# A change to a kernel

A Trainium2 kernel in Tile for eight cores. Each change is traced through the code before it is run; then its result is given, and at the end why.

## The inputs

From the reference program:

~~~python
kernel_name = 'mk_cond_resid_d4_seqx_r4_c06ce8'
~~~

The reference program's inputs, by name, type and shape, before any split over the cores:

~~~text
x: bfloat16 [32, 256, 256]
cond_1024: bfloat16 [32, 256]
L0_cond_W_z: bfloat16 [256, 256]
L0_cond_U_z: bfloat16 [256, 256]
L0_cond_C_z: bfloat16 [256, 256]
L0_cond_b_z: bfloat16 [256]
L0_cond_W_r: bfloat16 [256, 256]
L0_cond_U_r: bfloat16 [256, 256]
L0_cond_C_r: bfloat16 [256, 256]
L0_cond_b_r: bfloat16 [256]
L0_cond_W: bfloat16 [256, 256]
L0_cond_U: bfloat16 [256, 256]
L0_cond_C: bfloat16 [256, 256]
L0_cond_b: bfloat16 [256]
L1_cond_W: bfloat16 [256, 512]
L1_cond_b: bfloat16 [256]
L1_cond_alpha: bfloat16 [256]
L2_cond_W_f: bfloat16 [256, 256]
L2_cond_b_f: bfloat16 [256]
L2_cond_W_i: bfloat16 [256, 256]
L2_cond_b_i: bfloat16 [256]
L2_cond_W_h: bfloat16 [256, 256]
L2_cond_b_h: bfloat16 [256]
L3_cond_base_up: bfloat16 [256, 256]
L3_cond_base_down: bfloat16 [256, 256]
L3_cond_ln_gamma: bfloat16 [256]
L3_cond_ln_beta: bfloat16 [256]
L3_cond_W1: bfloat16 [256, 256]
L3_cond_bias1: bfloat16 [256]
L3_cond_W2: bfloat16 [256, 8192]
L3_cond_bias2: bfloat16 [8192]
~~~

## The kernel

This version passes the check below.

~~~python
from contextlib import ExitStack, nullcontext
from concourse import bass, mybir
from concourse.masks import make_identity
from concourse.replica_groups import CoreAddress, get_dma_mask_from_physical, logical_to_physical_core_id
AF = mybir.ActivationFunctionType
OP = mybir.AluOpType
BF = mybir.dt.bfloat16
F32 = mybir.dt.float32
NB, T, D = 4, 256, 256
EPS2 = 1e-8
RSQRT2 = 0.7071067811865476
NBT, NFT = 28, 12
NL1 = 4
def input_shard_spec():
    s = ("core_a", "core_b", "hbm")
    return {"x": (s, None, None), "L3_cond_W2": (None, s), "L3_cond_bias2": (s,)}
def kernel(tc, ins, outs):
    nc = tc.nc
    out = outs[0]
    V, S, G, PE = nc.vector, nc.scalar, nc.gpsimd, nc.tensor
    with tc.sbuf_pool(name="wp", bufs=1) as wp, tc.sbuf_pool(name="st", bufs=1) as st, tc.sbuf_pool(
        name="tp", bufs=2
    ) as tp, tc.psum_pool(name="pp", bufs=7) as pp, tc.psum_pool(name="pa", bufs=1) as pa:
        def ps(dt=F32):
            return pp.tile([128, 512 if dt is F32 else 1024], dt, name="ps", tag="ps")
        def ps2():
            return ps()[:].rearrange("p (b t) -> p b t", b=2)
        def tmp(name):
            return tp.tile([128, 2, T], BF, name=name, tag="b", bufs=NBT)
        def tmpf(name):
            return tp.tile([128, 2, T], F32, name=name, tag="f", bufs=NFT)
        acts = []
        def act(*a, **k):
            acts.append(S.activation(*a, **k))
        def act_copy(o, i):
            acts.append(S.copy(o, i))
        def loadw(name, eng, cols=D):
            t = wp.tile([128, 2, cols], BF, name="w_" + name)
            eng.dma_start(out=t[:], in_=ins[name].rearrange("(k p) c -> p k c", p=128))
            return t
        S.preload_act_table_set("sigmoid_and_others")
        warm = wp.tile([128, 512], BF, name="warm")
        V.memset(warm[:], 0.0)
        scratch = ps()
        for _ in range(12):
            PE.matmul(scratch[:], warm[:, 0:128], warm[:], start=True, stop=True)
        ident = wp.tile([128, 128], BF, name="ident")
        make_identity(nc, ident[:])
        rowsA = wp.tile([8, D], BF, name="rowsA")
        rowsB = wp.tile([128, D], BF, name="rowsB")
        G.memset(rowsB[:], 0.0)
        xin = wp.tile([128, NB, 2, D], BF, name="xin")
        def load_row(dst, i, name, eng):
            eng.dma_start(out=dst[i : i + 1, :], in_=ins[name].rearrange("(o d) -> o d", o=1))
        condall = wp.tile([32, D], BF, name="condall")
        for b in range(0, NB, 2):
            nc.sync.dma_start(out=xin[:, b : b + 2], in_=ins["x"][b : b + 2].rearrange("b (h p) d -> p b h d", p=128))
        pid = nc.sync.partition_id()
        nc.sync.dma_start(out=rowsA[0:4, :], in_=ins["cond_1024"][bass.ds(pid * NB, NB), :])
        Wz = loadw("L0_cond_W_z", nc.scalar)
        for i, n in enumerate(("L0_cond_b_z", "L0_cond_b_r", "L0_cond_b")):
            load_row(rowsA, 4 + i, n, nc.gpsimd)
        Wh = loadw("L0_cond_W", nc.scalar)
        Cz = loadw("L0_cond_C_z", nc.sync)
        Ch = loadw("L0_cond_C", nc.scalar)
        Wr = loadw("L0_cond_W_r", nc.sync)
        Cr = loadw("L0_cond_C_r", nc.scalar)
        Uz = loadw("L0_cond_U_z", nc.sync)
        Uh = loadw("L0_cond_U", nc.scalar)
        Ur = loadw("L0_cond_U_r", nc.sync)
        nc.gpsimd.dma_start(out=condall[:], in_=ins["cond_1024"][:, :])
        vecs = ["L1_cond_b", "L1_cond_alpha", "L2_cond_b_f", "L2_cond_b_i", "L2_cond_b_h", "L3_cond_ln_gamma",
                "L3_cond_ln_beta", "L3_cond_bias1"]
        for i, n in enumerate(vecs):
            load_row(rowsB, i, n, nc.sync)
        W1 = loadw("L3_cond_W1", nc.sync)
        L1W = loadw("L1_cond_W", nc.sync, 512)
        bias2 = wp.tile([128, 8], BF, name="bias2")
        nc.sync.dma_start(out=bias2[:], in_=ins["L3_cond_bias2"].rearrange("(m r) -> m r", r=8))
        W2 = loadw("L3_cond_W2", nc.sync, 1024)
        BD = loadw("L3_cond_base_down", nc.sync)
        BU = loadw("L3_cond_base_up", nc.sync)
        L2W = [loadw("L2_cond_" + n, nc.sync) for n in ("W_f", "W_i", "W_h")]
        vecT = wp.tile([128, 2, 16], F32, name="vecT")
        condT = wp.tile([128, 2, 4], BF, name="condT")
        BZ, BR, BH, B1, AL, BFG, BI, BHH, GA, BE, BB1 = 4, 5, 6, 8, 9, 10, 11, 12, 13, 14, 15
        def vec(i, e):
            return vecT[:, e, i : i + 1]
        def vectors(rows, n, at):
            p = ps(BF)
            for e in range(2):
                PE.transpose(p[:, e * 8 : e * 8 + n], rows[0:n, e * 128 : (e + 1) * 128], ident[0:n, 0:n])
            pv = p[:, 0:16].rearrange("p (e n) -> p e n", e=2)
            V.tensor_copy(vecT[:, :, at : at + n], pv[:, :, 0:n])
            if at == 0:
                V.tensor_copy(condT[:], pv[:, :, 0:4])
        xT = wp.tile([128, NB, 2, T], BF, name="xT")
        def xtrans(b):
            p = ps(BF)
            for e in range(2):
                for h in range(2):
                    PE.transpose(p[:, e * 256 + h * 128 : e * 256 + (h + 1) * 128], xin[:, b, h, e * 128 : (e + 1) * 128], ident[:])
            V.tensor_copy(xT[:, b], p[:, 0:512].rearrange("p (e t) -> p e t", e=2))
        v0 = wp.tile([128, 3, 2, 4], F32, name="v0")
        def cond0(m):
            C, bi = ((Cz, BZ), (Cr, BR), (Ch, BH))[m]
            pv = ps()
            for e in range(2):
                for k in range(2):
                    PE.matmul(pv[:, e * 4 : e * 4 + 4], C[:, k, e * 128 : (e + 1) * 128], condT[:, k], start=k == 0, stop=k == 1)
            for e in range(2):
                V.tensor_scalar(v0[:, m, e, :], pv[:, e * 4 : e * 4 + 4], vec(bi, e), None, op0=OP.add)
        xtrans(0)
        vectors(rowsA, 7, 0)
        cond0(0)
        cond0(2)
        xtrans(1)
        cond0(1)
        xtrans(2)
        xtrans(3)
        E2 = range(2)
        hbuf = [[st.tile([128, 2, 258], BF, name=f"h0_{b}_{i}") for i in range(2)] for b in range(NB)]
        for b in range(NB):
            for i in range(2):
                G.memset(hbuf[b][i][:, :, 0:1], 0.0)
        proj = [[None] * 3 for _ in range(NB)]
        rcur = [None] * NB
        hcur = [None] * NB
        flag = wp.tile([128, 2, NB], F32, name="flag")
        def sttile(name, b):
            return st.tile([128, 2, T], BF, name=f"{name}_{b}", tag=f"{name}_{b}")
        def one_minus(z):
            omz = tmpf("omz")
            G.tensor_scalar(omz[:], z[:], -1.0, 1.0, op0=OP.mult, op1=OP.add)
            return omz
        def scan_stage(z, hh, omz, hn):
            zhh = tmp("zhh")
            V.tensor_tensor(zhh[:], z[:], hh[:], op=OP.mult)
            for e in E2:
                V.tensor_tensor_scan(hn[:, e, 1:257], omz[:, e], zhh[:, e], 0.0, op0=OP.mult, op1=OP.add)
        def l0_first(b):
            got = {}
            for m, W, fn in ((0, Wz, AF.Sigmoid), (2, Wh, AF.Tanh), (1, Wr, AF.Sigmoid)):
                p = ps2()
                for e in E2:
                    for k in range(2):
                        PE.matmul(p[:, e], W[:, k, e * 128 : (e + 1) * 128], xT[:, b, k], start=k == 0, stop=k == 1)
                a = proj[b][m] = sttile(f"proj{m}", b)
                if m == 0:
                    dst = tmp("z")
                else:
                    dst = sttile("r" if m == 1 else "hh", b)
                got[m] = dst
                if m == 1:
                    for e in E2:
                        act(a[:, e], p[:, e], AF.Identity, bias=v0[:, m, e, b : b + 1])
                else:
                    V.tensor_tensor(a[:], p, v0[:, m, :, b : b + 1].to_broadcast([128, 2, T]), op=OP.add)
                act(dst[:], a[:], fn)
                if m == 0:
                    omz = one_minus(dst)
                if m == 2:
                    scan_stage(got[0], dst, omz, hbuf[b][0])
            rcur[b], hcur[b] = got[1], got[2]
            yield
        def gate_mm(b, m, U, rhs):
            p = ps2()
            PE.matmul(p, ident[:], proj[b][m][:], start=True, stop=False)
            for e in E2:
                for k in range(2):
                    PE.matmul(p[:, e], U[:, k, e * 128 : (e + 1) * 128], rhs[:, k, 0:T], start=False, stop=e == 1 and k == 1)
            return p
        def l0_iter(b, it, kind, last=False):
            hp = hbuf[b][(it + 1) % 2]
            hn = hbuf[b][it % 2]
            if kind == "F":
                act(rcur[b][:], gate_mm(b, 1, Ur, hp), AF.Sigmoid)
                yield
            rh, z = tmp("rh"), tmp("z")
            if kind != "Z":
                V.tensor_tensor(rh[:], rcur[b][:], hp[:, :, 0:T], op=OP.mult)
            act(z[:], gate_mm(b, 0, Uz, hp), AF.Sigmoid)
            omz = one_minus(z)
            yield
            if kind != "Z":
                act(hcur[b][:], gate_mm(b, 2, Uh, rh), AF.Tanh)
                yield
            scan_stage(z, hcur[b], omz, hn)
            yield
            if last:
                d = tmp("dif")
                G.tensor_tensor(d[:], hn[:, :, 1:257], hp[:, :, 1:257], op=OP.subtract)
                act(d[:], d[:], AF.Square, accum_out=flag[:, 0, b : b + 1])
        L1T = wp.tile([128, 4, D], BF, name="L1T")
        BUT = wp.tile([128, 2, D], BF, name="BUT")
        L2T = wp.tile([128, 3, 2, D], BF, name="L2T")
        leakd = wp.tile([128, 2, 128], mybir.dt.float16, name="leakd")
        leak = wp.tile([128, 2], F32, name="leak")
        lk = wp.tile([128, 2, 2], F32, name="lk")
        def wtrans(dst, src, cbs):
            p = ps(BF)
            for i, cb in enumerate(cbs):
                for o in range(2):
                    PE.transpose(p[:, i * 256 + o * 128 : i * 256 + (o + 1) * 128], src[:, o, cb * 128 : (cb + 1) * 128], ident[:])
            act_copy(dst, p[:, 0 : 256 * len(cbs)].rearrange("p (c o) -> p c o", o=256))
        def prep1():
            vectors(rowsB, 8, 8)
            wtrans(L1T[:], L1W, range(4))
            for e in range(2):
                V.tensor_scalar(leak[:, e : e + 1], vec(AL, e), -1.0, 1.0, op0=OP.mult, op1=OP.add)
                G.tensor_scalar(leakd[:, e], ident[:], leak[:, e : e + 1], None, op0=OP.mult)
                V.tensor_scalar(lk[:, e, 0:1], vec(AL, e), 0.0, 2.0, op0=OP.max, op1=OP.min)
                V.tensor_scalar(lk[:, e, 0:1], lk[:, e, 0:1], -1.0, 1.0, op0=OP.mult, op1=OP.add)
                V.tensor_scalar(lk[:, e, 1:2], lk[:, e, 0:1], -1.0, None, op0=OP.mult)
        def prep2():
            for m in range(3):
                wtrans(L2T[:, m], L2W[m], range(2))
            wtrans(BUT[:], BU, range(2))
        WD = st.tile([128, NB, 2, D], BF, name="WD")
        WU = st.tile([128, NB, 2, D], BF, name="WU")
        ad = {}
        def adapters_1():
            c4 = wp.tile([32, D], F32, name="c4")
            s4 = wp.tile([32, 8], F32, name="s4")
            rows2 = wp.tile([32, D], BF, name="rows2")
            V.tensor_reduce(s4[:, 0:1], condall[:], axis=mybir.AxisListType.X, op=OP.add)
            V.tensor_scalar(s4[:, 1:2], s4[:, 0:1], 1.0 / D, None, op0=OP.mult)
            V.tensor_scalar(c4[:], condall[:], s4[:, 1:2], None, op0=OP.subtract)
            sq = wp.tile([32, D], F32, name="sq")
            V.tensor_tensor(sq[:], c4[:], c4[:], op=OP.mult)
            V.tensor_reduce(s4[:, 2:3], sq[:], axis=mybir.AxisListType.X, op=OP.add)
            V.tensor_scalar(s4[:, 3:4], s4[:, 2:3], 1.0 / D, 1e-5, op0=OP.mult, op1=OP.add)
            G.memset(s4[:, 4:5], -0.5)
            G.tensor_tensor(s4[:, 5:6], s4[:, 3:4], s4[:, 4:5], op=OP.pow)
            V.tensor_scalar(rows2[:], c4[:], s4[:, 5:6], None, op0=OP.mult)
            p = ps(BF)
            for e in range(2):
                PE.transpose(p[:, e * 32 : e * 32 + 32], rows2[:, e * 128 : (e + 1) * 128], ident[0:32, 0:32])
            cT = wp.tile([128, 2, 32], BF, name="cT")
            for e in range(2):
                V.tensor_scalar(cT[:, e], p[:, e * 32 : e * 32 + 32], vec(GA, e), vec(BE, e), op0=OP.mult, op1=OP.add)
            p = ps()
            u = wp.tile([128, 2, 32], F32, name="u")
            er = wp.tile([128, 2, 32], F32, name="er")
            hT = wp.tile([128, 2, 32], BF, name="hT")
            for e in range(2):
                for k in range(2):
                    PE.matmul(p[:, e * 32 : e * 32 + 32], W1[:, k, e * 128 : (e + 1) * 128], cT[:, k], start=k == 0, stop=k == 1)
                V.tensor_scalar(u[:, e], p[:, e * 32 : e * 32 + 32], vec(BB1, e), None, op0=OP.add)
            act(er[:], u[:], AF.Erf, scale=RSQRT2)
            V.scalar_tensor_tensor(hT[:], er[:], 1.0, u[:], op0=OP.add, op1=OP.mult)
            ad["hT"] = hT
        wt = wp.tile([128, 8, 32], BF, name="wt")
        def adapters_2(cc):
            p = pa.tile([128, 512], F32, name="pa")
            W2v = W2[:].rearrange("p k (m r) -> p k m r", r=8)
            for r in range(8):
                for k in range(2):
                    PE.matmul(p[:, r * 32 : r * 32 + 32], W2v[:, k, :, r], ad["hT"][:, k], start=k == 0, stop=k == 1)
            snd = wp.tile([128, 8, 32], BF, name="snd")
            V.scalar_tensor_tensor(
                snd[:].rearrange("p s (b r) -> p r (s b)", r=8),
                p[:, 0:256].rearrange("p (r c) -> p r c", r=8),
                0.5,
                bias2[:].unsqueeze(2).to_broadcast([128, 8, 32]),
                op0=OP.mult,
                op1=OP.add,
            )
            cc.remote_dma_broadcast_einops(wt[:], snd[:], remote_sem=cc.sems[0], rearrange="R P S F -> S P R F")
            cc.wait_inc(cc.sems[0], 16, acquire=[wt[:]])
        def adapters_3():
            p = ps(BF)
            for g in range(8):
                PE.transpose(p[0:32, g * 128 : (g + 1) * 128], wt[:, g], ident[:])
            fac = wp.tile([32, 4, D], BF, name="fac")
            V.tensor_copy(fac[:], p[0:32, :].rearrange("p (q d) -> p q d", q=4))
            mask = wp.tile([32, NB], F32, name="mask")
            V.tensor_reduce(mask[:], ident[0:32, 0:32].rearrange("p (b r) -> p b r", r=8), axis=mybir.AxisListType.X, op=OP.add)
            ad["fac"], ad["mask"] = fac, mask
        def adapters_4(b):
            fac, mask = ad["fac"], ad["mask"]
            lm = tp.tile([32, 2, D], BF, name="lm")
            V.tensor_scalar(lm[:], fac[:, 1:3], mask[:, b : b + 1], None, op0=OP.mult)
            p = ps2()
            for e in range(2):
                PE.matmul(p[:, e], lm[:, 1, e * 128 : (e + 1) * 128], fac[:, 3], start=True, stop=True)
            V.tensor_tensor(WD[:, b], p, BD[:], op=OP.add)
            p = ps2()
            for e in range(2):
                PE.matmul(p[:, e], lm[:, 0, e * 128 : (e + 1) * 128], fac[:, 0], start=True, stop=True)
            V.tensor_tensor(WU[:, b], p, BUT[:], op=OP.add)
        x1 = [None] * NB
        x2 = [None] * NB
        pz1 = [None] * NB
        slope = [None] * NB
        last_step = [None] * NB
        hb1 = [[st.tile([128, 2, 258], BF, name=f"h1_{b}_{i}") for i in range(2)] for b in range(NB)]
        def add_bias(p, i, e):
            PE.matmul(p[:, e], rowsB[:, e * 128 : (e + 1) * 128], ident[:, i - 8 : i - 7].to_broadcast([128, T]), start=True, stop=False)
        def set_slope(b, y):
            sl = slope[b] = sttile("sl", b)
            act(sl[:], y, AF.Square)
            for e in E2:
                G.tensor_scalar(sl[:, e], sl[:, e], lk[:, e, 1:2], lk[:, e, 0:1], op0=OP.mult, op1=OP.add)
        def newton(b, i, gx, new_slope, last):
            hp = hb1[b][i % 2]
            hn = hb1[b][(i + 1) % 2]
            p = ps2()
            PE.matmul(p, ident[:], gx[:], start=True, stop=False)
            for e in E2:
                PE.matmul(p[:, e], leakd[:, e], hp[:, e, 1:257], start=False, stop=e == 1)
            y = tmp("y")
            act(y[:], p, AF.Tanh)
            yield
            if new_slope:
                set_slope(b, y[:])
            rho = tmp("rho")
            V.tensor_tensor(rho[:], y[:], hp[:, :, 2:258], op=OP.subtract)
            yield
            de = tmp("de")
            for e in E2:
                V.tensor_tensor_scan(de[:, e], slope[b][:, e], rho[:, e], 0.0, op0=OP.mult, op1=OP.add)
            V.tensor_tensor(hn[:, :, 2:258], hp[:, :, 2:258], de[:], op=OP.add)
            if last:
                last_step[b] = de
            yield
        def l1_first(b, h0):
            x1[b] = sttile("r", b)
            V.tensor_tensor(x1[b][:], xT[:, b], h0[:, :, 1:257], op=OP.add)
            for i in range(2):
                G.tensor_copy(hb1[b][i][:, :, 1], condT[:, :, b])
            p = ps2()
            for e in E2:
                add_bias(p, B1, e)
                for k in range(2):
                    PE.matmul(p[:, e], L1T[:, 2 + k, e * 128 : (e + 1) * 128], x1[b][:, k], start=False, stop=k == 1)
            yield
            pz1[b] = sttile("proj2", b)
            g = tmp("g")
            act(g[:], p, AF.Sigmoid)
            act_copy(pz1[b][:], p)
            yield
            gx = tmp("gx")
            V.tensor_tensor(gx[:], g[:], x1[b][:], op=OP.mult)
            act(hb1[b][0][:, :, 2:258], gx[:], AF.Tanh)
            yield
            yield from newton(b, 0, gx, True, False)
        def l1_iter(b, i, kind, last):
            hp = hb1[b][i % 2]
            if kind == "P":
                set_slope(b, hp[:, :, 2:258])
            p = ps2()
            PE.matmul(p, ident[:], pz1[b][:], start=True, stop=False)
            for e in E2:
                for k in range(2):
                    PE.matmul(p[:, e], L1T[:, k, e * 128 : (e + 1) * 128], hp[:, k, 1:257], start=False, stop=e == 1 and k == 1)
            g = tmp("g")
            act(g[:], p, AF.Sigmoid)
            yield
            gx = tmp("gx")
            V.tensor_tensor(gx[:], g[:], x1[b][:], op=OP.mult)
            yield
            yield from newton(b, i, gx, kind == "N", last)
        x3 = [None] * NB
        zer = wp.tile([128, T], BF, name="zer")
        V.memset(zer[:], 0.0)
        epsb = wp.tile([128, 1], F32, name="epsb")
        V.memset(epsb[:], EPS2)
        tri = wp.tile([128, T], BF, name="tri")
        G.memset(tri[:], 1.0)
        G.affine_select(out=tri[:], in_=tri[:], compare_op=OP.is_ge, fill=0.0, base=0, pattern=[[1, T]], channel_multiplier=-1)
        l2s = {}
        order = {}
        def l2_gates(b):
            h1 = hb1[b][NL1 % 2]
            x2[b] = sttile("proj0", b)
            V.tensor_tensor(x2[b][:], x1[b][:], h1[:, :, 2:258], op=OP.add)
            f, ig, sm = tmpf("fg"), tmpf("ig"), tmpf("sm")
            n = tmp("n")
            for m, dst, bi, fn in ((0, f, BFG, AF.Sigmoid), (1, ig, BI, AF.Sigmoid), (2, n, BHH, AF.Identity)):
                p = ps2()
                for e in E2:
                    add_bias(p, bi, e)
                    for k in range(2):
                        order["gates"] = PE.matmul(p[:, e], L2T[:, m, k, e * 128 : (e + 1) * 128], x2[b][:, k], start=False, stop=k == 1)
                with tc.issue_after(order["bar"].ins) if "bar" in order else nullcontext():
                    act(dst[:], p, fn)
                if m == 1:
                    G.tensor_tensor(sm[:], f[:], ig[:], op=OP.add)
            l2s[b] = (f, ig, n, sm)
        def l2_eps(b):
            f, ig, n, sm = l2s[b]
            t, fe = tmpf("t"), tmpf("fe")
            G.tensor_scalar(t[:], sm[:], EPS2, EPS2 * EPS2, op0=OP.mult, op1=OP.add)
            G.tensor_tensor(fe[:], f[:], t[:], op=OP.add)
            l2s[b] = (fe, ig, n, sm)
        def l2_ln(bs):
            with ExitStack() as stack:
                for i in acts[-24:]:
                    stack.enter_context(tc.issue_after(i.ins))
                pre = S.preload_act_table_set("natural_log_exp_and_others")
            with tc.issue_after(pre.ins):
                for b in bs:
                    ln = tmpf("ln")
                    act(ln[:], l2s[b][3][:], AF.Ln, bias=epsb[:])
                    l2_eps(b)
                    act(l2s[b][3][:], ln[:], AF.Exp, scale=-1.0)
            order["bar"] = acts[-1]
        def l2_scan(b):
            fn, ig, n, rc = l2s[b]
            V.tensor_tensor(fn[:], fn[:], rc[:], op=OP.mult)
            nw = tmp("nw")
            G.tensor_tensor(nw[:], ig[:], rc[:], op=OP.mult)
            V.tensor_tensor(nw[:], nw[:], n[:], op=OP.mult)
            sf, q = tmp("sf"), tmp("q")
            for e in E2:
                V.tensor_tensor_scan(sf[:, e, ::-1], fn[:, e, ::-1], zer[:], 1.0, op0=OP.mult, op1=OP.add)
            V.tensor_tensor(nw[:], nw[:], sf[:], op=OP.mult)
            p = ps(BF)
            for e in E2:
                for h in range(2):
                    PE.transpose(p[:, (e * 2 + h) * 128 : (e * 2 + h + 1) * 128], nw[:, e, h * 128 : (h + 1) * 128], ident[:])
            nwT = tp.tile([128, 2, 2, 128], BF, name="nwT", tag="b", bufs=NBT)
            act_copy(nwT[:], p[:, 0:512].rearrange("p (e h d) -> p e h d", e=2, h=2))
            yield
            for e in E2:
                V.tensor_tensor_scan(q[:, e], fn[:, e], zer[:], vec(b, e), op0=OP.mult, op1=OP.add)
            p = ps2()
            PE.matmul(p, ident[:], x2[b][:], start=True, stop=False)
            for e in E2:
                PE.matmul(p[:, e], nwT[:, e, 0], tri[:], start=False, stop=False)
                PE.matmul(p[:, e, 128:256], nwT[:, e, 1], tri[:, 0:128], start=False, stop=False)
            PE.matmul(p, ident[:], q[:], start=False, stop=True)
            x3[b] = sttile("proj1", b)
            act_copy(x3[b][:], p)
            yield
        yout = [st.tile([128, 2, D], BF, name=f"yout_{b}") for b in range(NB)]
        def l3(b):
            p = ps2()
            for e in E2:
                for k in range(2):
                    PE.matmul(p[:, e], WD[:, b, k, e * 128 : (e + 1) * 128], x3[b][:, k], start=k == 0, stop=k == 1)
            mid = tmp("mid")
            act(mid[:], p, AF.Gelu)
            yield
            p = ps2()
            for h in range(2):
                for k in range(2):
                    PE.matmul(p[:, h], mid[:, k, h::2], WU[:, b, k], start=k == 0, stop=False)
                for k in range(2):
                    PE.matmul(p[:, h, k * 128 : (k + 1) * 128], x3[b][:, k, h::2], ident[:], start=False, stop=k == 1)
            act_copy(yout[b][:], p)
            yield
        every = [wp.tile([128, 8, 2 * D], BF, name=f"every_{b}") for b in range(NB)]
        GROUPS = [list(range(8))]
        def gather(cc, bs):
            def store(r, b, src):
                nc.sync.dma_start(out=out[r * NB + b].rearrange("(p h) d -> p (h d)", h=2), in_=src)
            def mask_to_zero(arm, r):
                base = arm.logical - arm.logical % 8
                return get_dma_mask_from_physical(logical_to_physical_core_id(base + r), logical_to_physical_core_id(base))
            for arm in tc.SwitchCoreId([mybir.EngineType.Pool, mybir.EngineType.SP], n=128):
                me = arm.logical % 8
                if me:
                    dst = CoreAddress.from_physical(logical_to_physical_core_id(arm.logical - me))
                    for b in bs:
                        cc.remote_dma(
                            every[b][:, me],
                            yout[b][:].rearrange("p h d -> p (h d)"),
                            remote_sem=cc.sems[b],
                            pid=dst.pnc,
                            routing_id=dst.rid,
                            dma_engine_mask=mask_to_zero(arm, me),
                        )
                else:
                    if bs[0] == 0:
                        cc.wait_entry_barrier(synchronizes=[e[:] for e in every])
                    for b in bs:
                        store(0, b, yout[b][:].rearrange("p h d -> p (h d)"))
                        cc.wait_inc(cc.sems[b], sum(mask_to_zero(arm, r).bit_count() for r in range(1, 8)), acquire=[every[b][:]])
                        nc.sync.dma_start(
                            out=out.rearrange("(r b) (p h) d -> b p r (h d)", b=NB, h=2)[b][:, 1:8], in_=every[b][:, 1:8]
                        )
        def recurrent(b):
            yield from l0_first(b)
            for it, kind in enumerate("GFZF", 1):
                yield from l0_iter(b, it, kind, last=it == 4)
            yield from l1_first(b, hbuf[b][0])
            for i, kind in enumerate("NPC", 1):
                yield from l1_iter(b, i, kind, i == NL1 - 1)
            if b < 2:
                l2_gates(b)
                yield
        def lockstep(gens, offsets):
            live = list(zip(offsets, gens))
            tick = 0
            while live:
                live = [(o, c) for o, c in live if tick < o or next(c, "end") != "end"]
                tick += 1
                yield
        def tail(b):
            yield from l2_scan(b)
            yield from l3(b)
        def schedule():
            yield from lockstep([recurrent(b) for b in range(NB)], range(NB))
            for bs in ((0, 1), (2, 3)):
                for b in bs:
                    if b >= 2:
                        l2_gates(b)
                with tc.issue_after(order["bar"].ins) if "bar" in order else nullcontext():
                    l2_ln(bs)
            with tc.issue_after(order["gates"].ins):
                adapters_3()
                for b in range(NB):
                    adapters_4(b)
            yield
            yield from lockstep([tail(b) for b in range(NB)], range(NB))
            for b in range(NB):
                de = last_step[b]
                act(de[:], de[:], AF.Square, accum_out=flag[:, 1, b : b + 1])
            yield
        ticks = enumerate(schedule())
        def advance(upto):
            for tick in range(advance.at, upto):
                bar = order.get("bar")
                with tc.issue_after(bar.ins) if bar is not None else nullcontext():
                    if next(ticks, None) is None:
                        return
                    if tick in at:
                        at[tick]()
            advance.at = upto
        advance.at = 0
        at = {1: prep1, 2: adapters_1, 24: prep2}
        advance(4)
        with tc.collective(replica_groups=GROUPS, shared_outs=[wt[:]], sems=1) as cc:
            adapters_2(cc)
        advance(10)
        with tc.collective(replica_groups=GROUPS, shared_outs=[e[:] for e in every], sems=NB) as cc:
            advance(1000)
            gather(cc, range(NB))
~~~

## The check

Each version is built for the chip and then run in the instruction-level simulator with its race detector on. The run must end, and the outputs must be finite and agree with the reference within bounds. A version can fail by a data race, a semaphore race, a deadlock, NaN or inf, wrong values, a read of memory that it has not written, or a refusal by the build. The simulator fills memory that was never written with NaN and refuses most reads of bytes that still belong to an earlier tile. Tile gives a tile its slot at its first write; tiles of one tag take their slots in the order in which the code first writes them, while other ready work may be reordered; a deadlock over slots is found when the kernel is built. The race detector takes semaphore waits and drains, with what follows from them, as order. Queue order serves between TensorE's matmuls and transposes, except in the row-tile case below; on another engine it does not order a compute instruction's write after an earlier compute instruction's read, whatever the distance. It also counts as data races, when nothing orders them, two engines on one PSUM bank and 32-partition quadrant, reads included; two matmuls from different row tiles of one tiling mode into one bank and quadrant; and two Pool instructions in which different Q7 cores both read or both write the same 16 partitions, the cores being counted from each operand's start partition. A wait on an engine's compute instruction covers its earlier compute instructions. Most reads of SBUF or PSUM bytes last written under another tensor's name are refused, padding included.

## Change 1, to the kernel above

~~~diff
--- before.py
+++ after.py
@@ -8,6 +8,8 @@
 F32 = mybir.dt.float32
 NB, T, D = 4, 256, 256
 EPS2 = 1e-8
+LIMIT0, LIMIT1 = 512 * 2.0**-14, 512 * 2.0**-12
+SWEEPS = 256
 RSQRT2 = 0.7071067811865476
 NBT, NFT = 28, 12
 NL1 = 4
@@ -371,8 +373,7 @@
         G.affine_select(out=tri[:], in_=tri[:], compare_op=OP.is_ge, fill=0.0, base=0, pattern=[[1, T]], channel_multiplier=-1)
         l2s = {}
         order = {}
-        def l2_gates(b):
-            h1 = hb1[b][NL1 % 2]
+        def l2_gates(b, h1):
             x2[b] = sttile("proj0", b)
             V.tensor_tensor(x2[b][:], x1[b][:], h1[:, :, 2:258], op=OP.add)
             f, ig, sm = tmpf("fg"), tmpf("ig"), tmpf("sm")
@@ -481,6 +482,23 @@
                         nc.sync.dma_start(
                             out=out.rearrange("(r b) (p h) d -> b p r (h d)", b=NB, h=2)[b][:, 1:8], in_=every[b][:, 1:8]
                         )
+        fall = wp.tile([1, 8, 1], F32, name="fall")
+        again = wp.tile([1, 1], mybir.dt.int32, name="again")
+        def convergence(cc):
+            ok = wp.tile([128, 2, NB], BF, name="ok")
+            ones = wp.tile([128, 1], BF, name="ones")
+            mine = wp.tile([1, 1], F32, name="mine")
+            least = wp.tile([1, 1], F32, name="least")
+            G.memset(ones[:], 1.0)
+            for layer, limit in enumerate((LIMIT0, LIMIT1)):
+                V.tensor_scalar(ok[:, layer], flag[:, layer], limit, None, op0=OP.is_le)
+            p = ps()
+            PE.matmul(p[0:1, 0:8], ones[:], ok[:].rearrange("p l b -> p (l b)"), start=True, stop=True)
+            V.tensor_reduce(mine[:], p[0:1, 0:8], axis=mybir.AxisListType.X, op=OP.add)
+            cc.remote_dma_broadcast_einops(fall[:], mine[:], remote_sem=cc.sems[NB], repeat="R p f -> S p R f")
+            cc.wait_inc(cc.sems[NB], 16, acquire=[fall[:]])
+            V.tensor_reduce(least[:], fall[:], axis=mybir.AxisListType.XY, op=OP.min)
+            V.tensor_scalar(again[:], least[:], 128.0 * 2 * NB, None, op0=OP.is_lt)
         def recurrent(b):
             yield from l0_first(b)
             for it, kind in enumerate("GFZF", 1):
@@ -489,7 +507,7 @@
             for i, kind in enumerate("NPC", 1):
                 yield from l1_iter(b, i, kind, i == NL1 - 1)
             if b < 2:
-                l2_gates(b)
+                l2_gates(b, hb1[b][NL1 % 2])
                 yield
         def lockstep(gens, offsets):
             live = list(zip(offsets, gens))
@@ -506,7 +524,7 @@
             for bs in ((0, 1), (2, 3)):
                 for b in bs:
                     if b >= 2:
-                        l2_gates(b)
+                        l2_gates(b, hb1[b][NL1 % 2])
                 with tc.issue_after(order["bar"].ins) if "bar" in order else nullcontext():
                     l2_ln(bs)
             with tc.issue_after(order["gates"].ins):
@@ -535,6 +553,38 @@
         with tc.collective(replica_groups=GROUPS, shared_outs=[wt[:]], sems=1) as cc:
             adapters_2(cc)
         advance(10)
-        with tc.collective(replica_groups=GROUPS, shared_outs=[e[:] for e in every], sems=NB) as cc:
+        with tc.collective(replica_groups=GROUPS, shared_outs=[e[:] for e in every] + [fall[:]], sems=NB + 1) as cc:
             advance(1000)
+            convergence(cc)
             gather(cc, range(NB))
+        redo = nc.values_load(again[0:1, 0:1], min_val=0, max_val=1)
+        with tc.If(redo != 0):
+            order.clear()
+            for b in range(NB):
+                for _ in l0_first(b):
+                    pass
+            with tc.For_i(0, SWEEPS // 2):
+                for it in (1, 2):
+                    for _ in lockstep([l0_iter(b, it, "F") for b in range(NB)], range(NB)):
+                        pass
+            for _ in lockstep([l1_first(b, hbuf[b][0]) for b in range(NB)], range(NB)):
+                pass
+            with tc.For_i(0, SWEEPS // 2):
+                for i in (1, 2):
+                    for _ in lockstep([l1_iter(b, i, "N", False) for b in range(NB)], range(NB)):
+                        pass
+            acts.clear()
+            for b in range(NB):
+                l2_gates(b, hb1[b][1])
+            l2_ln(range(NB))
+            for _ in lockstep([tail(b) for b in range(NB)], range(NB)):
+                pass
+            with tc.collective(replica_groups=GROUPS, shared_outs=[e[:] for e in every], sems=NB) as cc:
+                for b in range(NB):
+                    cc.remote_dma_broadcast_einops(
+                        every[b][:], yout[b][:].rearrange("p h d -> p (h d)"), remote_sem=cc.sems[b], repeat="R p f -> S p R f"
+                    )
+                for b in range(NB):
+                    cc.wait_inc(cc.sems[b], 16, acquire=[every[b][:]])
+            for b in range(NB):
+                nc.sync.dma_start(out=out.rearrange("(r b) (p h) d -> b p r (h d)", b=NB, h=2)[b], in_=every[b][:])
~~~

### Trace

1. The hunks, in order.
 - Constants: `LIMIT0`, `LIMIT1` and `SWEEPS = 256` are added.
 - `l2_gates(b, h1)` now takes the state as an argument, and both old calls pass `hb1[b][NL1 % 2]`.
 - `fall` [1,8,1] F32, `again` [1,1] int32 and `convergence(cc)` are added, with `ok`, `ones`, `mine`, `least`, one `ps` tile and `cc.sems[NB]`.
 - The second collective gains `fall` in its shared outputs and has `sems=NB + 1`.
 - After it come `values_load` and a `tc.If` block that reruns L0, L1, L2, L3 and the exchange for all four batches. It uses tags "b" (28), "f" (12), "ps" (7) and the `sttile` tags.

2. `l2_gates` in the main path. `NL1 % 2` is 0, so `hb1[b][0]` is passed, the same tile as before. The last Newton step there is i = 3, where `hn = hb1[b][(3 + 1) % 2]` is `hb1[b][0]`. Nothing changes.

3. Who writes `flag` before `ok` reads it? `flag[:, 0, b]` comes from the `last` branch of `l0_iter` at it = 4. `flag[:, 1, b]` comes from the loop at the end of `schedule`. `advance(1000)` drains the schedule before `convergence` is traced, so all 8 columns are written. `G.memset(ones[:], 1.0)` fills all of `ones`.

4. The operands of `convergence`. The matmul has K = 128, a one-column stationary `ones` and an 8-column moving `ok`, both bf16, into `p[0:1, 0:8]` of one bank. `mine` is reduced by Vector from PSUM, which Vector may read. The sum of eight values of at most 128 goes to F32. `again` is an is_lt result, 0 or 1, written to int32 in SBUF. These are legal. `least` reduces [1,8,1] over XY, both free dimensions.

5. The semaphore of `fall`. `cc.sems[NB]` is index 4 of 5, used by this broadcast alone, and waited for 16, the same figure as the broadcast in `adapters_2`. The argument form `repeat=` is new here, and its definition is not printed. The gather keeps sems 0 to 3.

6. SBUF growth: `fall`, `again`, `ok`, `ones`, `mine` and `least` take a few tens of bytes each. The tags "b" and "f" keep their counts. Growth is small.

7. The hbuf indices in the fallback. `l0_first(b)` calls `scan_stage(..., hbuf[b][0])`. In the loop, it = 1 has hp = `hbuf[b][0]`, hn = `hbuf[b][1]`, and it = 2 has hp = `hbuf[b][1]`, hn = `hbuf[b][0]`. The first, a middle and the 128th trip are the same, each leaving the state in `hbuf[b][0]`, which `l1_first` receives.

8. The hb1 indices. `l1_first` runs `newton(b, 0, ...)`, leaving `hb1[b][1]`. i = 1 reads `hb1[b][1]` and writes `hb1[b][0]`; i = 2 goes back to `hb1[b][1]`. After every trip the state is in `hb1[b][1]`, and `l2_gates(b, hb1[b][1])` reads that one. `slope` is renewed with kind "N" in every step before its scan reads it.

9. Do issue edges from the main path leak into the block? `order.clear()` removes "bar" and "gates", so `l2_gates` takes `nullcontext()`. `acts.clear()` stands before the four `l2_gates` calls, so `acts[-24:]` in `l2_ln` names only their 12 activations, all in the same region. That closes.

10. Slots of tag "f" in the fallback. `tmpf` gives `tag="f", bufs=NFT`, NFT = 12. The earlier users in the block are the `omz` tiles, whose last reader is `scan_stage`; they are released before L2 needs their slots. Then
 `for b in range(NB): l2_gates(b, hb1[b][1])`
 makes `f, ig, sm = tmpf("fg"), tmpf("ig"), tmpf("sm")` for each b. First writes: b = 0 takes 3 slots, b = 1 makes it 6, b = 2 makes it 9, b = 3 makes it 12. `n` is a `tmp`, of tag "b", and takes none. All 12 slots are held.

11. What follows is `l2_ln(range(NB))`. For b = 0: `ln = tmpf("ln")`, first written by `act(ln[:], l2s[b][3][:], AF.Ln, ...)`. This is the 13th tile of the tag. Can any of the 12 be released without it?
 - `f0` is read by `sm` and then by `l2_eps`: `G.tensor_tensor(fe[:], f[:], t[:], ...)`. `t` and `fe` are further tiles of tag "f", first written after `ln` in code order, thus 14th and 15th.
 - `ig0` is last read in `l2_scan` by `G.tensor_tensor(nw[:], ig[:], rc[:], ...)`, where rc is `sm0` after `act(l2s[b][3][:], ln[:], AF.Exp, scale=-1.0)`. That needs `ln0`.
 - `sm0` is read by this very Ln, by t, and by `l2_scan`.
 - For b = 1, 2, 3 the same holds, with `ln1` to `ln3` later still in the tag.
 So `ln0` waits for a slot, and each holder waits for an instruction that needs `ln0` or a tile behind it.

12. Is this the same as the main path, which also makes four sets? There `l2_ln((0, 1))` runs with 6 tiles held, leaving 6 for ln, t and fe. Afterwards b = 0 and 1 hold fe, ig and sm, which is 6, and b = 2 and 3 add 6, again 12 when `ln2` asks. But `l2_scan(0)` can run then: its rc is already the Exp result. `G.tensor_tensor(nw[:], ig[:], rc[:])` and `V.tensor_tensor(fn[:], fn[:], rc[:])` take no "f" slot, being in place or of tag "b". The issue edge from "bar" holds only ACT instructions of the tails. So `ig0` and `sm0` can be released and `ln2` proceeds. In the fallback no batch has its rc yet, so that escape is missing.

13. Could the slot be found by reordering? Tiles of one tag are first written in code order, so `t0` or `fe0` cannot pass `ln0`, and even one free slot does not exist. Instructions outside the `If` cannot help, since the block is scheduled as a unit. The cycle does not depend on whether the branch is taken at run time; the build schedules its body either way.

14. The remaining places. The final exchange uses `sems[b]` for 16 each, with every wait before its store, and acquires `every[b]`. The "b" tag holds only the `n` tiles of four batches before the tails, well under 28. `values_load` reads `again` after its one writer. These show no fault in the printed lines; the inner code of the collective helpers is not printed.

15. Weighing. The slot cycle of steps 10 to 13 holds on every schedule and is met when the kernel is built, before any simulated run. The only thing that could come ahead is a builder refusal of the new broadcast form or of the control flow, for which no line gives cause. The forecast is a deadlock over the 12 slots of tag "f", with `ln` of batch 0 in the fallback's `l2_ln(range(NB))` as the waiting tile.

Verdict before the run: it deadlocks (chance of passing: 4 in 100).

### Result

The version deadlocked.

~~~text
concourse.bass_interp.DeadlockException: Deadlock detected!
Tile ln_3312 (needed by I-3313, InstActivation from kernel.py::36) is waiting for a slot of tag 'f' of pool 'tp' (bufs=12); all of that tag's slots are held by fg_3189, fg_3220, fg_3251, fg_3282, ig_3190, ig_3221, ig_3252, ig_3283, sm_3191, sm_3222, sm_3253, sm_3284.
If the tiles on a line above must be live at the same time, raise bufs= for their tag or give some of them another tag.
Core 0, ins I-3316, InstTensorScalarPtr from kernel.py::395 deadlocked waiting for instruction I-3313, InstActivation from kernel.py::36 to start in instruction I-3316
Core 0, ins I-3317, InstTensorTensor from kernel.py::396 deadlocked waiting for instruction I-3316, InstTensorScalarPtr from kernel.py::395 to complete in instruction I-3317
Core 0, ins I-3318, InstActivation from kernel.py::36 deadlocked waiting for instruction I-3313, InstActivation from kernel.py::36 to complete in instruction I-3318
Core 0, ins I-3318, InstActivation from kernel.py::36 deadlocked waiting for instruction I-3316, InstTensorScalarPtr from kernel.py::395 to complete in instruction I-3318
Core 0, ins I-3320, InstActivation from kernel.py::36 deadlocked waiting for instruction I-3317, InstTensorTensor from kernel.py::396 to start in instruction I-3320
Core 0, ins I-3323, InstTensorScalarPtr from kernel.py::395 deadlocked waiting for instruction I-3320, InstActivation from kernel.py::36 to start in instruction I-3323
Core 0, ins I-3324, InstTensorTensor from kernel.py::396 deadlocked waiting for instruction I-3323, InstTensorScalarPtr from kernel.py::395 to complete in instruction I-3324
Core 0, ins I-3325, InstActivation from kernel.py::36 deadlocked waiting for instruction I-3323, InstTensorScalarPtr from kernel.py::395 to complete in instruction I-3325
Core 0, ins I-3325, InstActivation from kernel.py::36 deadlocked waiting for instruction I-3320, InstActivation from kernel.py::36 to complete in instruction I-3325
[cut]
~~~

## Trying a fix

Steps 10 to 13 found it: `ln_3312` is the 13th live tile of tag 'f', while four each of fg, ig and sm hold `bufs=12`. The call `l2_ln(range(NB))` set it off. A repair must retire one pair's tiles before the next pair's `ln`, within the same 12 slots.

~~~diff
--- before.py
+++ after.py
@@ -575,9 +575,10 @@
                         pass
             acts.clear()
-            for b in range(NB):
-                l2_gates(b, hb1[b][1])
-            l2_ln(range(NB))
-            for _ in lockstep([tail(b) for b in range(NB)], range(NB)):
-                pass
+            for bs in ((0, 1), (2, 3)):
+                for b in bs:
+                    l2_gates(b, hb1[b][1])
+                l2_ln(bs)
+                for _ in lockstep([tail(b) for b in bs], range(2)):
+                    pass
             with tc.collective(replica_groups=GROUPS, shared_outs=[e[:] for e in every], sems=NB) as cc:
                 for b in range(NB):
~~~

Each pair holds 6 tiles of tag 'f' before its `ln`, so `ln`, `t` and `fe` find slots, and its tails free the rest without needing the next pair. The second `l2_ln` takes exactly 24 activations (12 gates, 4 logarithm stage, 8 tails), all inside the block. No SBUF is added. The risk is a fault that the deadlock hid, in the new broadcast, the branch or the loops, whose helpers are not printed. Chance of passing: 77 in 100.

The patched version passed the check.

The run confirms that the pairwise loop builds and passes; it was not run on a chip, and the result does not show whether the branch was taken. The patch cures the fault and gives up the four-batch lockstep of the tails. "A repair must retire one pair's tiles before the next pair's `ln`" is too strong: as step 12 shows, early reads in `l2_scan` free enough slots. Moving the tails was not tested alone.

## Why change 1 failed

The rule comes from the check's text: tiles of one tag are first written in code order, so no later tile of the tag can pass one that waits for a slot. When all the slots of the tag are held, the holders are then stuck if the last reader of each needs the waiting tile or one behind it. Before the change, `l2_ln((0, 1))` was traced ahead of the gates of 2 and 3, so `l2_scan(0)` could run and release `ig` and `sm`.

On a chip. The build stops while the instructions are being ordered, so no program exists and nothing reaches a chip.

The trace in hindsight. The forecast was right. Steps 10 and 11 decided it, and both hold. Step 12 rightly names what protects the main path.

Step 15's doubt is settled: no refusal of `repeat=` or of the control flow came ahead of the deadlock. Step 5 left the definition of `repeat=` open, and step 14 left the inner code of the collective helpers open. The failing build stopped before anything was simulated; the patched version keeps those lines and passed the check.

To carry over. When a helper written for pairs of batches is called for all batches at once, count the tiles of its tag that are live at each new allocation. Where they fill the slots, check that some holder's last reader can run without the waiting tile or one first written later in that tag.
